# A change to a kernel

A Trainium2 kernel in Tile for eight cores. Each change is traced through the code before it is run; then its result is given, and at the end why.

## The reference

~~~python
import numpy as np
import jax
import jax.numpy as jnp
def _softmax(x, axis=-1):
    return jax.nn.softmax(x, axis=axis)
def _gelu(x):
    return jax.nn.gelu(x, approximate=True)
def _silu(x):
    return jax.nn.silu(x)
def _sigmoid(x):
    return jax.nn.sigmoid(x)
def _layernorm(x, axis=-1, eps=1e-05):
    m = jnp.mean(x, axis=axis, keepdims=True)
    v = jnp.var(x, axis=axis, keepdims=True)
    return (x - m) / jnp.sqrt(v + eps)
def _scatter_add(tgt, idx, src, axis=0):
    return tgt.at[idx].add(src)
def _segment_sum(src, seg, n):
    return jax.ops.segment_sum(src, seg, n)
kernel_name = 'mk_adaln_d1_jaxref_r8_9bf67d'
def setup_float32(seed: int=0):
    np.random.seed(seed)
    _w = jnp.asarray
    def _L0_attn_setup():
        import jax, jax.numpy as jnp
        import numpy as np
        DMODEL = 256
        HEADS = 16
        DHEAD = DMODEL // HEADS
        key = jax.random.key(0)
        ks = jax.random.split(key, 9)
        s = 0.02
        x = jax.random.normal(ks[0], (4, 256, DMODEL), dtype=jnp.float32)
        Wq = jax.random.normal(ks[1], (DMODEL, DMODEL), dtype=jnp.float32) * s
        bq = jax.random.normal(ks[2], (DMODEL,), dtype=jnp.float32) * s
        Wk = jax.random.normal(ks[3], (DMODEL, DMODEL), dtype=jnp.float32) * s
        bk = jax.random.normal(ks[4], (DMODEL,), dtype=jnp.float32) * s
        Wv = jax.random.normal(ks[5], (DMODEL, DMODEL), dtype=jnp.float32) * s
        bv = jax.random.normal(ks[6], (DMODEL,), dtype=jnp.float32) * s
        Wo = jax.random.normal(ks[7], (DMODEL, DMODEL), dtype=jnp.float32) * s
        bo = jax.random.normal(ks[8], (DMODEL,), dtype=jnp.float32) * s
        return {'x': x, 'Wq': Wq, 'bq': bq, 'Wk': Wk, 'bk': bk, 'Wv': Wv, 'bv': bv, 'Wo': Wo, 'bo': bo}
    _L0_attn_in = _L0_attn_setup()
    def _L0_ffn_setup():
        import jax, jax.numpy as jnp
        import numpy as np
        NUM_EXPERTS = 8
        TOP_K = 2
        EMB = 256
        MLP = 512
        B, S = (4, 128)
        key = jax.random.key(0)
        ks = jax.random.split(key, 5)
        scale_x = 1.0
        return {'x': jax.random.normal(ks[0], (B, S, EMB), dtype=jnp.float32), 'gate_kernel': jax.random.normal(ks[1], (EMB, NUM_EXPERTS), dtype=jnp.float32) / np.sqrt(EMB), 'w0_kernel': jax.random.normal(ks[2], (NUM_EXPERTS, EMB, MLP), dtype=jnp.float32) / np.sqrt(EMB), 'w1_kernel': jax.random.normal(ks[3], (NUM_EXPERTS, EMB, MLP), dtype=jnp.float32) / np.sqrt(EMB), 'wo_kernel': jax.random.normal(ks[4], (NUM_EXPERTS, MLP, EMB), dtype=jnp.float32) / np.sqrt(MLP)}
    _L0_ffn_in = _L0_ffn_setup()
    _L0_c = _w((lambda *s: np.random.randn(*s).astype(np.float32) * 0.05)(4, 256))
    _L0_wmod = _w((lambda *s: np.random.randn(*s).astype(np.float32) * 0.05)(256, 6 * 256) * 256 ** (-0.5))
    _d = {'L0_attn_x': _L0_attn_in['x'], 'L0_attn_Wq': _L0_attn_in['Wq'], 'L0_attn_bq': _L0_attn_in['bq'], 'L0_attn_Wk': _L0_attn_in['Wk'], 'L0_attn_bk': _L0_attn_in['bk'], 'L0_attn_Wv': _L0_attn_in['Wv'], 'L0_attn_bv': _L0_attn_in['bv'], 'L0_attn_Wo': _L0_attn_in['Wo'], 'L0_attn_bo': _L0_attn_in['bo'], 'L0_ffn_gate_kernel': _L0_ffn_in['gate_kernel'], 'L0_ffn_w0_kernel': _L0_ffn_in['w0_kernel'], 'L0_ffn_w1_kernel': _L0_ffn_in['w1_kernel'], 'L0_ffn_wo_kernel': _L0_ffn_in['wo_kernel'], 'L0_c': _L0_c, 'L0_wmod': _L0_wmod}
    _x0 = _d['L0_attn_x']
    _d['L0_attn_x'] = jax.random.normal(jax.random.fold_in(jax.random.key(0), 1), (4, 256, 256), dtype=_x0.dtype)
    del _x0
    return _d
def reference_float32(L0_attn_x, L0_attn_Wq, L0_attn_bq, L0_attn_Wk, L0_attn_bk, L0_attn_Wv, L0_attn_bv, L0_attn_Wo, L0_attn_bo, L0_ffn_gate_kernel, L0_ffn_w0_kernel, L0_ffn_w1_kernel, L0_ffn_wo_kernel, L0_c, L0_wmod):
    def _L0_attn_ref(x, Wq, bq, Wk, bk, Wv, bv, Wo, bo):
        import jax, jax.numpy as jnp
        import numpy as np
        DMODEL = 256
        HEADS = 16
        DHEAD = DMODEL // HEADS
        b, l, _ = x.shape
        q = (x @ Wq + bq).reshape(b, l, HEADS, DHEAD)
        k = (x @ Wk + bk).reshape(b, l, HEADS, DHEAD)
        v = (x @ Wv + bv).reshape(b, l, HEADS, DHEAD)
        a = jnp.einsum('blhd,bLhd->bhlL', q, k) * (1.0 / DHEAD)
        a = jax.nn.softmax(a, axis=-1)
        prefinal = jnp.einsum('bhlL,bLhd->blhd', a, v)
        out = prefinal.reshape(b, l, HEADS * DHEAD) @ Wo + bo
        return out
    def _L0_ffn_ref(x, gate_kernel, w0_kernel, w1_kernel, wo_kernel):
        import jax, jax.numpy as jnp
        import numpy as np
        NUM_EXPERTS = 8
        TOP_K = 2
        EMB = 256
        MLP = 512
        B, S = (4, 128)
        gate_logits = jnp.einsum('bsd,de->bse', x, gate_kernel)
        top_k_weights, top_k_indices = jax.lax.top_k(gate_logits, TOP_K)
        top_k_weights = jax.nn.softmax(top_k_weights.astype(jnp.float32), axis=-1).astype(x.dtype)
        one_hot = jax.nn.one_hot(top_k_indices, NUM_EXPERTS, dtype=x.dtype)
        combine = jnp.einsum('bsk,bske->bse', top_k_weights, one_hot)
        h0 = jnp.einsum('bsd,edm->bsem', x, w0_kernel)
        h1 = jnp.einsum('bsd,edm->bsem', x, w1_kernel)
        inter = jax.nn.silu(h0) * h1
        out = jnp.einsum('bse,bsem,emd->bsd', combine, inter, wo_kernel)
        return out
    x = L0_attn_x
    mod = (_silu(L0_c) @ L0_wmod).reshape(L0_c.shape[0], 6, 1, -1)
    sa, ca, ga, sb, cb, gb = (mod[:, 0], mod[:, 1], mod[:, 2], mod[:, 3], mod[:, 4], mod[:, 5])
    ga = (2 * (ga >= 0) - 1) * jnp.maximum(jnp.abs(ga), 0.25)
    gb = (2 * (gb >= 0) - 1) * jnp.maximum(jnp.abs(gb), 0.25)
    h = _layernorm(x, axis=-1) * (1 + ca) + sa
    x = x + ga * _L0_attn_ref(h, L0_attn_Wq, L0_attn_bq, L0_attn_Wk, L0_attn_bk, L0_attn_Wv, L0_attn_bv, L0_attn_Wo, L0_attn_bo)
    h = _layernorm(x, axis=-1) * (1 + cb) + sb
    x = x + gb * _L0_ffn_ref(h, L0_ffn_gate_kernel, L0_ffn_w0_kernel, L0_ffn_w1_kernel, L0_ffn_wo_kernel)
    return x
_drawn_inputs = setup_float32
def setup_float32(seed=0):
    import zlib
    import numpy as np
    out = dict(_drawn_inputs(seed))
    spreads = {}
    factors = {'L0_attn_Wq': 8.0,
     'L0_attn_bq': 8.0,
     'L0_attn_Wk': 8.0,
     'L0_attn_bk': 8.0,
     'L0_attn_Wv': 8.0,
     'L0_attn_bv': 8.0,
     'L0_attn_Wo': 8.0,
     'L0_attn_bo': 7.72}
    for name, (base, spread) in spreads.items():
        noise = np.random.default_rng([zlib.crc32(name.encode()), seed]).standard_normal(out[name].shape)
        drawn = base * np.exp(spread * noise) if base else spread * noise
        out[name] = jnp.asarray(drawn.astype(out[name].dtype))
    for name, factor in factors.items():
        out[name] = (out[name] * factor).astype(out[name].dtype)
    return out
def setup_inputs():
    return {k: jnp.asarray(v).astype(jnp.bfloat16) for k, v in setup_float32(0).items()}
def reference(**inputs):
    out = reference_float32(**{k: v.astype(jnp.float32) for k, v in inputs.items()})
    return jax.tree.map(lambda v: v.astype(jnp.bfloat16), out)
~~~

## The kernel

This version passes the check below.

~~~python
import concourse.bass as bass
from concourse import mybir
from concourse.libnrt import (
    PhysicalAddress,
    get_dma_mask_from_physical,
    logical_to_physical_core_id,
)
AF = mybir.ActivationFunctionType
ALU = mybir.AluOpType
AX = mybir.AxisListType
ET = mybir.EngineType
BF = mybir.dt.bfloat16
F32 = mybir.dt.float32
N_EXPERTS = 8
N_DENSE = 2
CAP = 64
BANK = 2048
def input_shard_spec():
    batch = ("core_a", "core_b")
    return {"L0_attn_x": (batch, None, None), "L0_c": (batch, None)}
def kernel(tc, ins, outs):
    nc = tc.nc
    with (
        tc.sbuf_pool(name="sb", bufs=1) as sb,
        tc.psum_pool(name="ps", bufs=1) as ps,
        nc.allow_non_contiguous_dma(reason="bias and condition columns"),
        nc.allow_low_precision(reason="bf16 operands"),
    ):
        every = sb.tile([128, 8, 256], BF, name="every")
        with tc.manual_schedule(engines={ET.PE, ET.DVE, ET.Activation, ET.SP, ET.Pool}):
            mine, spid = compute(tc, nc, sb, ps, ins, outs)
        gather(tc, nc, every, mine, spid, outs[0])
def gather(tc, nc, every, mine, spid, out):
    with tc.collective(replica_groups=[list(range(8))], shared_outs=[every[:]], sems=1) as cc:
        (recv,) = cc.sems
        for arm in tc.SwitchCoreId([ET.Pool], n=256):
            rank = arm.logical % 8
            me = int(arm) % 128
            core = lambda r: logical_to_physical_core_id(arm.logical - rank + r, arm.node_id_4, trn_type="TRN2")
            if rank == 0:
                cc.wait_entry_barrier(synchronizes=[])
                total = sum(bin(get_dma_mask_from_physical(core(r), me)).count("1") for r in range(1, 8))
                cc.wait_inc(recv, total, acquire=[every[:]])
            else:
                pa = PhysicalAddress.from_phys(core(0))
                cc.remote_dma(
                    every[:, rank, :], mine[:], remote_sem=recv, pid=pa.pnc, routing_id=pa.rid,
                    dma_engine_mask=get_dma_mask_from_physical(me, core(0)),
                )
    o_view = out.rearrange("b (h p) d -> p (b h) d", p=128)
    nc.scalar.dma_start(out=o_view[:, 0, :], in_=mine[:])
    nc.sync.dma_start(out=o_view[:, 1:8, :], in_=every[:, 1:8, :], cond=spid == 0)
def rsqrt(act, out, var, tmp, eps):
    act.activation(tmp, var, AF.Ln, bias=eps)
    act.activation(out, tmp, AF.Exp, scale=-0.5)
def compute(tc, nc, sb, ps, ins, outs):
    pe, dve, act, pool = nc.tensor, nc.vector, nc.scalar, nc.gpsimd
    def bank(name, shape, b, dtype=F32):
        return ps.tile(shape, dtype, name=name, offset=b * BANK)
    def tile(name, shape, dtype=BF):
        return sb.tile(shape, dtype, name=name)
    x, c, wmod = ins["L0_attn_x"], ins["L0_c"], ins["L0_wmod"]
    x_sb = tile("x_sb", [128, 2, 256])
    nc.sync.dma_start(out=x_sb[:], in_=x[0].rearrange("(t p) d -> p t d", p=128))
    cT = tile("cT", [128, 2])
    act.dma_start(out=cT[:], in_=c[0].rearrange("(k p) -> p k", p=128))
    act.preload_act_table_set("natural_log_exp_and_others")
    wm = tile("wm", [128, 2, 1536])
    wm_src = wmod.rearrange("(k p) n -> p k n", p=128)
    def load_mod(lo, hi):
        nc.sync.dma_start(out=wm[:, :, lo:hi], in_=wm_src[:, :, lo:hi])
    def load_w(name):
        t = tile("w" + name, [128, 2, 256])
        nc.sync.dma_start(out=t[:], in_=ins["L0_attn_W" + name].rearrange("(k p) n -> p k n", p=128))
        return t
    bpad = tile("bpad", [1, 2, 16, 32])
    brow = tile("brow", [1, 256])
    def load_bpad(i, name):
        pool.dma_start(out=bpad[:, i, :, 0:16], in_=ins["L0_attn_b" + name].rearrange("(h j) -> h j", j=16).unsqueeze(0))
    warm = tile("warm", [128, 512])
    dve.memset(warm[:], 0.0)
    wq_pad = tile("wq_pad", [128, 2, 16, 32])
    wk_pad = tile("wk_pad", [128, 2, 16, 32])
    mpad = tile("mpad", [128, 4, 2, 4, 32])
    v_sb = tile("v_sb", [128, 2, 16, 17])
    one = tile("one", [1, 128])
    bvrow = tile("bvrow", [128, 256])
    dve.memset(bpad[:, :, :, 16:32], 0.0)
    dve.memset(bpad[:, 1, :, 16:17], 1.0)
    dve.memset(one[:], 1.0)
    dve.memset(wk_pad[:], 0.0)
    dve.memset(wq_pad[:], 0.0)
    onef = tile("onef", [128, 1], F32)
    pool.memset(onef[:], 1.0)
    eps = tile("eps", [128, 1], F32)
    pool.memset(eps[:], 1e-5)
    load_bpad(1, "k")
    load_bpad(0, "q")
    ident = tile("ident", [128, 128])
    pool.memset(ident[:], 1.0)
    pool.affine_select(
        out=ident[:], in_=ident[:], compare_op=ALU.is_equal, fill=0.0, base=0,
        pattern=[[-1, 128]], channel_multiplier=1,
    )
    pool.memset(v_sb[:, :, :, 16:17], 1.0)
    pool.memset(bvrow[:].bitcast(F32), 0.0)
    ppid = pe.partition_id()
    load_mod(0, 512)
    wk = load_w("k")
    wq = load_w("q")
    wv = load_w("v")
    nc.sync.dma_start(out=bvrow[0:1, :], in_=ins["L0_attn_bv"][:].unsqueeze(0))
    load_mod(512, 768)
    load_mod(768, 1280)
    load_mod(1280, 1536)
    wo = load_w("o")
    gate = tile("gate", [128, 2, 8])
    w0s, w1s, wos = ([tile(f"{n}_{e}", [128, k, m]) for e in range(N_EXPERTS)] for n, k, m in (("w0", 2, 512), ("w1", 2, 512), ("wo", 4, 256)))
    def load_e(n, t, e):
        nc.sync.dma_start(out=t[e][:], in_=ins[f"L0_ffn_{n}_kernel"][e].rearrange("(k p) n -> p k n", p=128))
    for es in ((0,), (1,), (2, 3), (4, 5), (6, 7)):
        for e in es:
            load_e("w0", w0s, e)
            load_e("w1", w1s, e)
        for e in es:
            load_e("wo", wos, e)
    spid = nc.sync.partition_id()
    def warm_up(b, n, cols=512):
        w_ps = bank(f"warm_ps{b}", [128, 512], b)
        for _ in range(n):
            pe.matmul(w_ps[:, 0:cols], warm[:, 0:128], warm[:, 0:cols], start=True, stop=True)
    warm_up(7, 6)
    cth = tile("cth", [128, 2], F32)
    sc = tile("sc", [128, 2])
    act.activation(cth[:], cT[:], AF.Exp, scale=-1.0)
    st1 = tile("st1", [128, 2, 6], F32)
    mv1 = tile("mv1", [128, 2, 2], F32)
    ve1 = tile("ve1", [128, 2], F32)
    rs1 = tile("rs1", [128, 2], F32)
    dve.bn_stats(st1[:, 0, :], x_sb[:, 0, :])
    dve.bn_stats(st1[:, 1, :], x_sb[:, 1, :])
    dve.bn_aggr(mv1[:, 0, :], st1[:, 0, :])
    dve.bn_aggr(mv1[:, 1, :], st1[:, 1, :])
    rsqrt(act, rs1[:], mv1[:, :, 1], ve1[:], eps[:])
    xc = tile("xc", [128, 2, 256])
    dg = tile("dg", [128, 2, 128])
    pool.tensor_scalar(xc[:, 1, :], x_sb[:, 1, :], mv1[:, 1, 0:1], None, op0=ALU.subtract)
    dve.tensor_scalar_add(cth[:], cth[:], 1.0)
    dve.reciprocal(cth[:], cth[:])
    dve.scalar_tensor_tensor(sc[:], cth[:], 2.0, cT[:], op0=ALU.mult, op1=ALU.mult)
    dve.tensor_scalar(xc[:, 0, :], x_sb[:, 0, :], mv1[:, 0, 0:1], None, op0=ALU.subtract)
    for t in range(2):
        dve.tensor_scalar(dg[:, t, :], ident[:], rs1[:, t : t + 1], None, op0=ALU.mult)
    sc_bc = tile("sc_bc", [128, 2, 128])
    pool.tensor_copy(sc_bc[:], sc[:].unsqueeze(2).broadcast_to([128, 2, 128]))
    pool.memset(mpad[:].rearrange("p i j h q -> p (i j h q)").bitcast(F32), 0.0)
    tri = tile("tri", [128, 128])
    slot = tile("slot", [128, CAP], F32)
    iota8 = tile("iota8", [128, 8], F32)
    pool.iota(iota8[:], pattern=[[1, 8]], base=0, channel_multiplier=0, allow_small_or_imprecise_dtypes=True)
    pool.memset(tri[:], 1.0)
    pool.affine_select(
        out=tri[:], in_=tri[:], compare_op=ALU.is_ge, fill=0.0, base=0, pattern=[[1, 128]], channel_multiplier=-1,
    )
    pool.iota(slot[:], pattern=[[1, CAP]], base=1, channel_multiplier=0, allow_small_or_imprecise_dtypes=True)
    pool.dma_start(out=brow[:], in_=ins["L0_attn_bo"][:].unsqueeze(0))
    pool.dma_start(out=gate[:], in_=ins["L0_ffn_gate_kernel"].rearrange("(k p) n -> p k n", p=128))
    modT_ps = bank("modT_ps", [128, 12], 0)
    def mod_cols(dst, j0, j1):
        for j in range(j0, j1):
            for k in range(2):
                pe.matmul(dst[:, j - j0 : j - j0 + 1], wm[:, k, j * 128 : j * 128 + 128], sc[:, k : k + 1], start=k == 0, stop=k == 1)
    mod_cols(modT_ps, 0, 4)
    modT = tile("modT", [128, 4], F32)
    act.mul(modT[:, 0:2], modT_ps[:, 0:2], 0.5)
    act.activation(modT[:, 2:4], modT_ps[:, 2:4], AF.Identity, scale=0.5, bias=onef[:])
    dve.tensor_copy(wk_pad[:, :, :, 0:16], wk[:].rearrange("p k (h j) -> p k h j", j=16))
    dve.tensor_copy(wq_pad[:, :, :, 0:16], wq[:].rearrange("p k (h j) -> p k h j", j=16))
    hT = tile("hT", [128, 2, 256])
    hT_ps = [bank(f"hT_ps{k}", [128, 256], 2 + k) for k in range(2)]
    for t in range(2):
        for k in (1, 0):
            pe.matmul(hT_ps[k][:, t * 128 : t * 128 + 128], xc[:, t, k * 128 : k * 128 + 128], dg[:, t, :], start=True, stop=True)
    act.activation(hT[:, 1, :], hT_ps[1][:], AF.Identity, scale=modT[:, 3:4], bias=modT[:, 1:2])
    dve.tensor_scalar(hT[:, 0, :], hT_ps[0][:], modT[:, 2:3], modT[:, 0:1], op0=ALU.mult, op1=ALU.add)
    own = bass.ds((ppid % 2) * 128, 128)
    q_ps = [bank(f"q_ps{u}", [128, 2, 128], 1 + 3 * u) for u in range(2)]
    k_ps = [bank(f"k_ps{ch}", [128, 256], b) for ch, b in enumerate((2, 3, 5, 6))]
    q_sb = tile("q_sb", [128, 4, 128])
    k_sb = tile("k_sb", [128, 4, 256])
    def head_cols(w, k, ch):
        return w[:, k, ch * 4 : ch * 4 + 4, :].rearrange("p h j -> p (h j)")
    def bias_row(b, ch):
        return bpad[:, b, ch * 4 : ch * 4 + 4, :].rearrange("o h j -> o (h j)")
    qkb = tile("qkb", [128, 2, 4], F32)
    for b in range(2):
        for ch in range(4):
            pe.matmul(modT_ps[:, 4 + 4 * b + ch : 5 + 4 * b + ch], bias_row(b, ch), one[:, 0:1], start=True, stop=True)
    dve.tensor_copy(qkb[:].rearrange("p b c -> p (b c)"), modT_ps[:, 4:12])
    pe.matmul(q_ps[0][:], warm[:, 0:128], warm[:, 0:256], start=True, stop=False, skip_group_check=True)
    for ch in range(2):
        pe.matmul(q_ps[0][:, ch, :], bias_row(0, ch), one[:, 0:128], start=False, stop=False, skip_group_check=True)
    graw = tile("graw", [128, 2, 256], F32)
    gs = tile("gs", [128, 2, 256], F32)
    gt = tile("gt", [128, 2, 256], F32)
    g = tile("g", [128, 2, 256], F32)
    wo_ga = tile("wo_ga", [128, 2, 256])
    bo_ga = tile("bo_ga", [1, 256])
    def gate_cols(g_ps, j):
        for k in range(2):
            pe.matmul(g_ps, sc_bc[:, k, :], wm[:, k, j * 256 : j * 256 + 256], start=k == 0, stop=k == 1)
    def clamp(i, parts):
        if 0 in parts:
            pool.tensor_scalar(gs[:, i, :], graw[:, i, :], 0.0, 0.5, op0=ALU.is_ge, op1=ALU.subtract)
            pool.tensor_mul(gt[:, i, :], graw[:, i, :], gs[:, i, :])
        if 1 in parts:
            pool.tensor_scalar(gt[:, i, :], gt[:, i, :], 0.125, 4.0, op0=ALU.max, op1=ALU.mult)
        if 2 in parts:
            pool.tensor_mul(g[:, i, :], gt[:, i, :], gs[:, i, :])
    def q_proj(u):
        for j in range(2):
            for k in (1, 0):
                pe.matmul(
                    q_ps[u][:, j, :], head_cols(wq_pad, k, 2 * u + j), hT[:, k, own],
                    start=u == 1 and k == 1, stop=k == 0, skip_group_check=u == 0,
                )
    def q_copy(u):
        if u == 0:
            act.copy(q_sb[:, 0:2, :], q_ps[0][:])
        else:
            for j in range(2):
                act.activation(q_sb[:, 2 + j, :], q_ps[1][:, j, :], AF.Identity, bias=qkb[:, 0, 2 + j : 3 + j])
    def k_proj(ch):
        for k in (1, 0):
            pe.matmul(k_ps[ch][:], head_cols(wk_pad, k, ch), hT[:, k, :], start=k == 1, stop=k == 0)
    def k_copy(ch):
        if ch % 2 == 0:
            dve.tensor_scalar_add(k_sb[:, ch, :], k_ps[ch][:], qkb[:, 1, ch : ch + 1])
        else:
            act.activation(k_sb[:, ch, :], k_ps[ch][:], AF.Identity, bias=qkb[:, 1, ch : ch + 1])
    q_proj(0)
    k_proj(0)
    k_proj(1)
    q_copy(0)
    k_copy(0)
    k_copy(1)
    q_proj(1)
    k_proj(2)
    q_copy(1)
    k_copy(2)
    s_ps = [bank(f"s_ps{i}", [128, 2, 2, 256], 2 * i) for i in range(2)]
    def scores(u, order=[(j, gr) for j in range(2) for gr in range(4)]):
        for j, gr in order:
            ch = 2 * u + j
            r = slice(32 * gr, 32 * gr + 32)
            pe.matmul(s_ps[2 * u + gr // 2][:, gr % 2, j, :], q_sb[r, ch, :], k_sb[r, ch, :], start=True, stop=True)
    scores(0, [(0, 0), (0, 1), (0, 2), (1, 0), (1, 1), (0, 3), (1, 2), (1, 3)])
    k_proj(3)
    k_copy(3)
    v_ps = bank("v_ps", [128, 2, 256], 4)
    for t in range(2):
        for k in range(2):
            pe.matmul(v_ps[:, t, :], hT[:, k, t * 128 : t * 128 + 128], wv[:, k, :], start=k == 0, stop=False)
        pe.matmul(v_ps[:, t, :], tri[:], bvrow[:], start=False, stop=True)
    act.copy(v_sb[:, :, :, 0:16], v_ps[:].rearrange("p t (h j) -> p t h j", j=16))
    g0_ps = bank("g0_ps", [128, 256], 7)
    gate_cols(g0_ps[:], 2)
    qm = tile("qm", [128, 4, 128])
    pT = tile("pT", [128, 4, 2, 2, 2, 128])
    att = tile("att", [128, 2, 128])
    attT = tile("attT", [128, 2, 128])
    rsum = tile("rsum", [128, 4, 2, 2], F32)
    def row_max(i):
        s = i % 2
        m_out = mpad[:, i, :, 2 * s : 2 * s + 2, 16].rearrange("p j g -> p g j")
        dve.tensor_reduce(m_out, s_ps[i][:], axis=AX.X, op=ALU.max, negate=True)
    qm_args = {}
    m_banks = (6, 2, 4, 1)
    m_ps = {}
    def warm_into(t, n):
        for _ in range(n):
            pe.matmul(t, warm[:, 0:128], warm[:, 0:256], start=True, stop=True, skip_group_check=True)
    def shift_q(i, warmth=0):
        u = i // 2
        m_ps[i] = bank(f"m_ps{i}", [128, 2, 128], m_banks[i])
        warm_into(m_ps[i][:], warmth)
        pe.matmul(m_ps[i][:], ident[:], q_sb[:, 2 * u : 2 * u + 2, :], start=True, stop=False, skip_group_check=True)
    def shift_m(i):
        u, s = i // 2, i % 2
        for j in range(2):
            pe.matmul(m_ps[i][:, j, :], mpad[:, i, j].rearrange("p h j -> p (h j)"), ident[:], start=False, stop=True, skip_group_check=True)
        half = slice(64 * s, 64 * s + 64)
        qm_args[i] = qm[half, 2 * u : 2 * u + 2, :], m_ps[i][half]
    def shifted(i):
        u, s = i // 2, i % 2
        st = bank(f"st_ps{i}", [128, 2, 2, 2, 128], 2 * i)
        for j in range(2):
            ch = 2 * u + j
            for kc in range(2):
                for gg in range(2):
                    gr = 2 * s + gg
                    r = slice(32 * gr, 32 * gr + 32)
                    pe.matmul(st[:, gg, j, kc, :], k_sb[r, ch, kc * 128 : kc * 128 + 128], qm[r, ch, :], start=True, stop=True)
        return st
    def probs(i, st):
        act.activation(pT[:, i], st[:], AF.Exp, scale=1.0 / 16.0)
    o_ps = {}
    def weighted(i):
        u, s = i // 2, i % 2
        o_ps[i] = bank(f"o_ps{i}", [128, 2, 2, 17], 2 * i)
        for j in range(2):
            for gg in range(2):
                h = (2 * u + j) * 4 + 2 * s + gg
                for kc in range(2):
                    pe.matmul(o_ps[i][:, j, gg, :], pT[:, i, gg, j, kc, :], v_sb[:, kc, h, :], start=kc == 0, stop=kc == 1)
    def normalize(i):
        u, s = i // 2, i % 2
        dve.reciprocal(rsum[:, i], o_ps[i][:, :, :, 16])
        a = att[:, u, :].rearrange("p (j s g d) -> p j s g d", j=2, s=2, g=2)[:, :, s]
        dve.tensor_mul(a, o_ps[i][:, :, :, 0:16], rsum[:, i].unsqueeze(3).broadcast_to([128, 2, 2, 16]))
    t_ps = {}
    def att_bias(u):
        dve.tensor_copy(attT[:, u, :], t_ps[u][:])
    def att_transpose(u, bias=True):
        t_ps[u] = bank(f"t_ps{u}", [128, 128], 4 * u, BF)
        pe.transpose(t_ps[u][:], att[:, u, :], ident[:])
        if bias:
            att_bias(u)
    def exp(i, st, j):
        flat = "p g j c q -> p (g j c q)"
        cols = slice(0, 384) if j == 0 else slice(384, 1024)
        act.activation(pT[:, i].rearrange(flat)[:, cols], st[:].rearrange(flat)[:, cols], AF.Exp, scale=1.0 / 16.0)
    row_max(0)
    row_max(1)
    shift_q(0, 1)
    shift_m(0)
    act.copy(*qm_args[0])
    act.mul(graw[:, 0, :], g0_ps[:], 0.5)
    clamp(0, (0, 1, 2))
    pool.tensor_mul(wo_ga[:], wo[:], g[:, 0, :].unsqueeze(1).broadcast_to([128, 2, 256]))
    pool.tensor_mul(bo_ga[:], brow[:], g[0:1, 0, :])
    s_ps.append(bank("s_ps2", [128, 2, 2, 256], 4))
    scores(1, [(0, 0), (0, 1), (1, 0), (1, 1)])
    row_max(2)
    s0 = shifted(0)
    exp(0, s0, 0)
    shift_q(1)
    shift_m(1)
    act.copy(*qm_args[1])
    s_ps.append(bank("s_ps3", [128, 2, 2, 256], 6))
    scores(1, [(0, 2), (0, 3), (1, 2), (1, 3)])
    row_max(3)
    exp(0, s0, 1)
    s1 = shifted(1)
    shift_q(2)
    shift_m(2)
    exp(1, s1, 0)
    act.copy(*qm_args[2])
    exp(1, s1, 1)
    weighted(0)
    shift_q(3, 2)
    shift_m(3)
    s2 = shifted(2)
    probs(2, s2)
    dve.tensor_copy(*qm_args[3])
    normalize(0)
    x1 = bank("x1", [128, 256], 3)
    warm_into(x1[:], 1)
    s3 = shifted(3)
    warm_into(x1[:], 3)
    g1_ps = bank("g1_ps", [128, 256], 1)
    gate_cols(g1_ps[:], 5)
    pe.matmul(x1[:], ident[:], x_sb[:, bass.ds(ppid % 2, 1), :].rearrange("p o d -> p (o d)"), start=True, stop=False)
    weighted(1)
    normalize(1)
    probs(3, s3)
    weighted(2)
    normalize(2)
    rows_ps = bank("rows_ps", [128, 2, 256], 5)
    gate_cols(rows_ps[:, 0, :], 4)
    weighted(3)
    att_transpose(0, False)
    gate_cols(rows_ps[:, 1, :], 3)
    pe.matmul(x1[:], one[:], bo_ga[:], start=False, stop=False)
    normalize(3)
    att_bias(0)
    att_transpose(1)
    pe.matmul(x1[:], attT[:, 0, :], wo_ga[:, 0, :], start=False, stop=False)
    pe.matmul(x1[:], attT[:, 1, :], wo_ga[:, 1, :], start=False, stop=True)
    act.mul(graw[:, 1, :], g1_ps[:], 0.5)
    scale2 = tile("scale2", [128, 256], F32)
    shift2 = tile("shift2", [128, 256], F32)
    shift_b = tile("shift_b", [1, 256])
    act.activation(scale2[:], rows_ps[:, 0, :], AF.Identity, scale=0.5, bias=onef[:])
    act.mul(shift_b[:], rows_ps[0:1, 1, :], 0.5)
    act.mul(shift2[:], rows_ps[:, 1, :], 0.5)
    st2 = tile("st2", [128, 6], F32)
    mv2 = tile("mv2", [128, 2], F32)
    ve2 = tile("ve2", [128, 1], F32)
    rs2 = tile("rs2", [128, 1], F32)
    dve.bn_stats(st2[:], x1[:])
    dve.bn_aggr(mv2[:], st2[:])
    rsqrt(act, rs2[:], mv2[:, 1:2], ve2[:], eps[:])
    xc2 = tile("xc2", [128, 256])
    dg2 = tile("dg2", [128, 128])
    h2T = tile("h2T", [128, 2, 128])
    def center2(k):
        d = slice(k * 128, k * 128 + 128)
        dve.scalar_tensor_tensor(xc2[:, d], x1[:, d], mv2[:, 0:1], scale2[:, d], op0=ALU.subtract, op1=ALU.mult)
    center2(0)
    center2(1)
    dve.tensor_scalar(dg2[:], ident[:], rs2[:], None, op0=ALU.mult)
    h2_ps = [bank(f"h2_ps{k}", [128, 128], 2 * k) for k in range(2)]
    def shift_row(dst, k, w):
        pe.matmul(dst, shift_b[:, k * 128 : k * 128 + 128], one[:, 0:w], start=True, stop=False, skip_group_check=True)
    warm_up(7, 4)
    for k in (1, 0):
        shift_row(h2_ps[k][:], k, 128)
    warm_up(7, 1)
    for k in (0, 1):
        pe.matmul(h2_ps[k][:], xc2[:, k * 128 : k * 128 + 128], dg2[:], start=False, stop=True, skip_group_check=True)
    act.copy(h2T[:, 1, :], h2_ps[1][:])
    dve.tensor_copy(h2T[:, 0, :], h2_ps[0][:])
    h2 = tile("h2", [128, 256])
    dve.scalar_tensor_tensor(h2[:], xc2[:], rs2[:], shift2[:], op0=ALU.mult, op1=ALU.add)
    junk = tile("junk", [128, 1], F32)
    act.activation(junk[:], onef[:], AF.Silu)
    x1_sb = tile("x1_sb", [128, 256], F32)
    gb = g[:, 1, :]
    clamp(1, (0, 1, 2))
    h_banks = ((4, 5), (6, 7))
    its = {}
    hs = {}
    def ffn_in(name, banks, parts, which=(0, 1), ms=range(4)):
        if name not in hs:
            hs[name] = [bank(f"{n}_{name}", [128, 4, 128], b) for n, b in zip(("h0", "h1"), banks)]
        for i in which:
            h, ws = hs[name][i], (w0s, w1s)[i]
            for e, src, cols in parts:
                for m in ms:
                    for k in range(2):
                        pe.matmul(h[:, m, cols], ws[e][:, k, m * 128 : m * 128 + 128], src[:, k, cols], start=k == 0, stop=k == 1)
    def gated(name):
        h0, h1 = hs[name]
        s0 = tile(f"s0_{name}", [128, 4, 128])
        its[name] = tile(f"it_{name}", [128, 4, 128])
        act.activation(s0[:], h0[:], AF.Silu)
        dve.tensor_mul(its[name][:], s0[:], h1[:])
    everyone = slice(0, 128)
    halves = (slice(0, CAP), slice(CAP, 2 * CAP))
    acc = tile("acc", [128, 256], F32)
    cw = tile("cw", [128, 8], F32)
    mine = tile("mine", [128, 256])
    def dense_in(e, *part):
        ffn_in(f"d{e}", h_banks[e % 2], [(e, h2T, everyone)], *part)
    def dense_out(y):
        for m in range(4):
            pe.matmul(y[:], its["d0"][:, m, :], wos[0][:, m, :], start=m == 0, stop=m == 3)
    def weigh_dense():
        act.activation(cw1_bc[:], ident[:], AF.Identity, scale=0.0, bias=cw[:, 1:2])
        w_ps = bank("w_ps", [128, 128], 1)
        pe.matmul(w_ps[:], cw1_bc[:], ident[:], start=True, stop=True)
        return w_ps
    def put_dense(i):
        for m in range(4):
            pe.matmul(
                mo[:, i, 0:128], it1w[:, m, :], wog[:, m, i * 128 : i * 128 + 128],
                start=False, stop=False, skip_group_check=True,
            )
    def gate_wo(ms):
        for m in ms:
            pool.tensor_mul(wog[:, m, :], wos[1][:, m, :], gb)
    l_ps = bank("l_ps", [128, 8], 1)[:]
    count_ps = bank("count_ps", [128, 16], 0)
    cum_ps, cnt_ps = count_ps[:, 0:8], count_ps[0:1, 8:16]
    top = tile("top", [128, 8], F32)
    idx = tile("idx", [128, 8], mybir.dt.uint32)
    idf = tile("idf", [128, 2], F32)
    dl = tile("dl", [128, 1], F32)
    th = tile("th", [128, 1], F32)
    w12 = tile("w12", [128, 2], F32)
    cw2 = tile("cw2", [128, 8], F32)
    mask = tile("mask", [128, 8])
    pos = tile("pos", [128, 8], F32)
    most = tile("most", [1, 1], F32)
    flag = tile("flag", [1, 1], mybir.dt.int32)
    def pair_of(p):
        e = N_DENSE + 2 * p
        return e, e + 1
    n_pairs = (N_EXPERTS - N_DENSE) // 2
    pick = [tile(f"pick_{p}", [128, 128]) for p in range(n_pairs)]
    pickw = [tile(f"pickw_{p}", [128, 128]) for p in range(n_pairs)]
    seen = tile("seen", [1, 1], F32)
    wog = tile("wog", [128, 4, 256])
    cw1_bc = tile("cw1_bc", [128, 128])
    it1w = tile("it1w", [128, 4, 128])
    xs = tile("xs", [128, n_pairs, 2, 128])
    putT = tile("putT", [128, n_pairs, 128])
    def pick_slots(eng, p):
        for e, cols in zip(pair_of(p), halves):
            eng.tensor_scalar(pick[p][:, cols], slot[:], pos[:, e : e + 1], None, op0=ALU.is_equal)
    def take(ps_):
        t_ps = bank(f"take_{ps_[0]}", [128, len(ps_), 2, 128], 1 if 0 in ps_ else 3)
        for i, p in enumerate(ps_):
            for k in range(2):
                pe.matmul(t_ps[:, i, k, :], h2[:, k * 128 : k * 128 + 128], pick[p][:], start=True, stop=True)
        return t_ps
    def taken(ps_, t_ps):
        for i, p in enumerate(ps_):
            act.copy(xs[:, p], t_ps[:, i])
    def turn():
        for p in range(n_pairs):
            pe.matmul(turn_ps[:, p * 128 : p * 128 + 128], pickw[p][:], ident[:], start=True, stop=True)
        act.copy(putT[:].rearrange("q p t -> q (p t)"), turn_ps[:, 0 : n_pairs * 128])
    def weigh_slots(eng, p):
        for e, cols in zip(pair_of(p), halves):
            eng.tensor_scalar(pickw[p][:, cols], slot[:], pos[:, e : e + 1], cw[:, e : e + 1], op0=ALU.is_equal, op1=ALU.mult)
    def pair_in(p, *part):
        ffn_in(f"p{p}", h_banks[p % 2], [(e, xs[:, p], cols) for e, cols in zip(pair_of(p), halves)], *part)
    ys = tile("ys", [128, n_pairs, 256])
    def pair_out(p, banks, n):
        for i, b in enumerate(banks):
            y = bank(f"yp_{p}_{i}", [128, n], b)
            d = slice(i * n, i * n + n)
            for m in range(4):
                for e, rows in zip(pair_of(p), halves):
                    pe.matmul(y[rows, :], its[f"p{p}"][:, m, rows], wos[e][:, m, d], start=m == 0, stop=m == 3)
            dve.tensor_mul(ys[:, p, d], y[:], gb[:, d])
    def put(p, which=(0, 1)):
        for i in which:
            pe.matmul(
                mo[:, i, 0:128], putT[:, p, :], ys[:, p, i * 128 : i * 128 + 128],
                start=p == 0, stop=p == n_pairs - 1, skip_group_check=True,
            )
    def overflow():
        over = tile("over", [128, 8], F32)
        acc2 = tile("acc2", [128, 256], F32)
        dve.tensor_scalar(over[:], pos[:], float(CAP), None, op0=ALU.is_gt)
        dve.tensor_mul(over[:], over[:], cw[:])
        dve.memset(acc2[:], 0.0)
        for e in range(N_DENSE, N_EXPERTS):
            ffn_in(f"o{e}", h_banks[1], [(e, h2T, everyone)])
            gated(f"o{e}")
            y = bank(f"yo_{e}", [128, 256], 0)
            for m in range(4):
                pe.matmul(y[:], its[f"o{e}"][:, m, :], wos[e][:, m, :], start=m == 0, stop=m == 3)
            dve.scalar_tensor_tensor(acc2[:], y[:], over[:, e : e + 1], acc2[:], op0=ALU.mult, op1=ALU.add)
        dve.tensor_mul(acc2[:], acc2[:], gb)
        dve.tensor_add(acc[:], acc[:], acc2[:])
    gate_wo((0, 1))
    for k in range(2):
        pe.matmul(l_ps, h2T[:, k, :], gate[:, k, :], start=k == 0, stop=k == 1)
    dve.max(top[:], l_ps)
    dve.tensor_scalar(mask[:], l_ps, top[:, 1:2], None, op0=ALU.is_ge)
    dense_in(0, (0,))
    dense_in(0, (1,), range(1))
    pe.matmul(cum_ps, tri[:], mask[:], start=True, stop=True)
    pe.matmul(cnt_ps, tri[:, 127:128], mask[:], start=True, stop=True)
    dense_in(0, (1,), range(1, 4))
    dve.max_index(idx[:], top[:], l_ps)
    dve.tensor_sub(dl[:], top[:, 0:1], top[:, 1:2])
    dve.tensor_copy(idf[:], idx[:, 0:2])
    dve.tensor_mul(pos[:], cum_ps, mask[:])
    pick_slots(dve, 0)
    for p in range(1, n_pairs):
        pick_slots(pool, p)
    gate_wo((2, 3))
    dve.tensor_reduce(most[:], cnt_ps[:, N_DENSE:], axis=AX.X, op=ALU.max)
    gated("d0")
    act.activation(th[:], dl[:], AF.Tanh, scale=0.5)
    act.copy(x1_sb[:], x1[:])
    dense_in(1, (0,))
    taken((0,), take((0,)))
    dense_in(1, (1,))
    dve.tensor_scalar(w12[:, 0:1], th[:], 0.5, 0.5, op0=ALU.mult, op1=ALU.add)
    dve.tensor_scalar(w12[:, 1:2], th[:], -0.5, 0.5, op0=ALU.mult, op1=ALU.add)
    dve.tensor_copy(flag[:], most[:])
    dve.tensor_scalar(cw[:], iota8[:], idf[:, 0:1], w12[:, 0:1], op0=ALU.is_equal, op1=ALU.mult)
    gated("d1")
    dve.tensor_scalar(cw2[:], iota8[:], idf[:, 1:2], w12[:, 1:2], op0=ALU.is_equal, op1=ALU.mult)
    dve.tensor_add(cw[:], cw[:], cw2[:])
    weigh_slots(pool, 0)
    weigh_slots(pool, 1)
    pair_in(0, (0,))
    t12 = take((1, 2))
    pair_in(0, (1,))
    gated("p0")
    taken((1, 2), t12)
    y_0 = bank("y_0", [128, 256], 0)
    dense_out(y_0)
    dve.scalar_tensor_tensor(acc[:], y_0[:], cw[:, 0:1], gb, op0=ALU.mult, op1=ALU.mult)
    weigh_slots(dve, 2)
    pool.tensor_add(acc[:], acc[:], x1_sb[:])
    pair_in(1, (0,))
    w_ps = weigh_dense()
    pair_in(1, (1,))
    dve.tensor_mul(it1w[:], its["d1"][:], w_ps[:].unsqueeze(1).broadcast_to([128, 4, 128]))
    gated("p1")
    pair_in(2)
    gated("p2")
    turn_ps = bank("turn_ps", [128, n_pairs * 128], 3)
    turn()
    pair_out(0, (0,), 256)
    mo = bank("mo", [128, 2, 512], 2)
    pair_out(1, (1,), 256)
    pair_out(2, (6, 7), 128)
    for i in range(2):
        put(0, (i,))
        put_dense(i)
        put(1, (i,))
        put(2, (i,))
    dve.tensor_copy(seen[:], acc[0:1, 0:1])
    most_rv = nc.values_load(
        flag[0:1, 0:1], engines=(ET.PE, ET.DVE, ET.Activation), min_val=0, max_val=128,
        skip_runtime_bounds_check_because="a count of the tokens of one expert",
    )
    with tc.If(most_rv > CAP):
        overflow()
    dve.tensor_add(mine[:].rearrange("p (i d) -> p i d", i=2), mo[:, :, 0:128], acc[:].rearrange("p (i d) -> p i d", i=2))
    return mine, spid
~~~

## The check

Each version is built for the chip and then run in the instruction-level simulator with its race detector on. The run must end, and the outputs must be finite and agree with the reference within bounds. A version can fail by a data race, a semaphore race, a deadlock, NaN or inf, wrong values, a read of memory that it has not written, or a refusal by the build. The simulator fills memory that was never written with NaN and refuses most reads of bytes that still belong to an earlier tile. Tile gives a tile its slot at its first write; tiles of one tag take their slots in the order in which the code first writes them, while other ready work may be reordered; a deadlock over slots is found when the kernel is built.

## Change 1, to the kernel above

~~~diff
--- before.py
+++ after.py
@@ -12,7 +12,7 @@
 BF = mybir.dt.bfloat16
 F32 = mybir.dt.float32
 N_EXPERTS = 8
-N_DENSE = 2
+N_DENSE = 1
 CAP = 64
 BANK = 2048
 def input_shard_spec():
@@ -96,6 +96,7 @@
     pool.memset(eps[:], 1e-5)
     load_bpad(1, "k")
     load_bpad(0, "q")
+    pool.memset(bvrow[:].bitcast(F32), 0.0)
     ident = tile("ident", [128, 128])
     pool.memset(ident[:], 1.0)
     pool.affine_select(
@@ -103,7 +104,6 @@
         pattern=[[-1, 128]], channel_multiplier=1,
     )
     pool.memset(v_sb[:, :, :, 16:17], 1.0)
-    pool.memset(bvrow[:].bitcast(F32), 0.0)
     ppid = pe.partition_id()
     load_mod(0, 512)
     wk = load_w("k")
@@ -422,13 +422,12 @@
     act.copy(h2T[:, 1, :], h2_ps[1][:])
     dve.tensor_copy(h2T[:, 0, :], h2_ps[0][:])
     h2 = tile("h2", [128, 256])
-    dve.scalar_tensor_tensor(h2[:], xc2[:], rs2[:], shift2[:], op0=ALU.mult, op1=ALU.add)
     junk = tile("junk", [128, 1], F32)
     act.activation(junk[:], onef[:], AF.Silu)
     x1_sb = tile("x1_sb", [128, 256], F32)
     gb = g[:, 1, :]
     clamp(1, (0, 1, 2))
-    h_banks = ((4, 5), (6, 7))
+    h_banks = ((7, 0), (4, 5), (6, 7))
     its = {}
     hs = {}
     def ffn_in(name, banks, parts, which=(0, 1), ms=range(4)):
@@ -451,25 +450,28 @@
     acc = tile("acc", [128, 256], F32)
     cw = tile("cw", [128, 8], F32)
     mine = tile("mine", [128, 256])
-    def dense_in(e, *part):
-        ffn_in(f"d{e}", h_banks[e % 2], [(e, h2T, everyone)], *part)
+    def dense_in(*part):
+        ffn_in("d0", (4, 5), [(0, h2T, everyone)], *part)
+    def lone_in():
+        h_s = bank("h_s", [128, 2, 4, CAP], 6)
+        for i, ws in enumerate((w0s, w1s)):
+            for m in range(4):
+                for k in range(2):
+                    pe.matmul(h_s[:, i, m], ws[1][:, k, m * 128 : m * 128 + 128], xs_s[:, k], start=k == 0, stop=k == 1)
+        return h_s
+    def lone_gated(h_s):
+        s0 = tile("s0_s", [128, 4, CAP])
+        act.activation(s0[:], h_s[:, 0], AF.Silu)
+        dve.tensor_mul(it_s[:], s0[:], h_s[:, 1])
+    def lone_out():
+        y = bank("y_s", [128, 128], 0)
+        for m in range(4):
+            for i, rows in enumerate(halves):
+                pe.matmul(y[rows, :], it_s[:, m, :], wos[1][:, m, i * 128 : i * 128 + 128], start=m == 0, stop=m == 3)
+        dve.tensor_mul(ys_s[:], y[:], gb_s[:])
     def dense_out(y):
         for m in range(4):
             pe.matmul(y[:], its["d0"][:, m, :], wos[0][:, m, :], start=m == 0, stop=m == 3)
-    def weigh_dense():
-        act.activation(cw1_bc[:], ident[:], AF.Identity, scale=0.0, bias=cw[:, 1:2])
-        w_ps = bank("w_ps", [128, 128], 1)
-        pe.matmul(w_ps[:], cw1_bc[:], ident[:], start=True, stop=True)
-        return w_ps
-    def put_dense(i):
-        for m in range(4):
-            pe.matmul(
-                mo[:, i, 0:128], it1w[:, m, :], wog[:, m, i * 128 : i * 128 + 128],
-                start=False, stop=False, skip_group_check=True,
-            )
-    def gate_wo(ms):
-        for m in ms:
-            pool.tensor_mul(wog[:, m, :], wos[1][:, m, :], gb)
     l_ps = bank("l_ps", [128, 8], 1)[:]
     count_ps = bank("count_ps", [128, 16], 0)
     cum_ps, cnt_ps = count_ps[:, 0:8], count_ps[0:1, 8:16]
@@ -488,35 +490,36 @@
         e = N_DENSE + 2 * p
         return e, e + 1
     n_pairs = (N_EXPERTS - N_DENSE) // 2
+    pick_s = tile("pick_s", [128, CAP])
+    pickw_s = tile("pickw_s", [128, 2, CAP])
+    xs_s = tile("xs_s", [128, 2, CAP])
+    it_s = tile("it_s", [128, 4, CAP])
+    ys_s = tile("ys_s", [128, 128])
+    gb_s = tile("gb_s", [128, 128])
     pick = [tile(f"pick_{p}", [128, 128]) for p in range(n_pairs)]
     pickw = [tile(f"pickw_{p}", [128, 128]) for p in range(n_pairs)]
     seen = tile("seen", [1, 1], F32)
-    wog = tile("wog", [128, 4, 256])
-    cw1_bc = tile("cw1_bc", [128, 128])
-    it1w = tile("it1w", [128, 4, 128])
     xs = tile("xs", [128, n_pairs, 2, 128])
-    putT = tile("putT", [128, n_pairs, 128])
+    putT = tile("putT", [128, n_pairs + 1, 128])
     def pick_slots(eng, p):
         for e, cols in zip(pair_of(p), halves):
             eng.tensor_scalar(pick[p][:, cols], slot[:], pos[:, e : e + 1], None, op0=ALU.is_equal)
-    def take(ps_):
-        t_ps = bank(f"take_{ps_[0]}", [128, len(ps_), 2, 128], 1 if 0 in ps_ else 3)
-        for i, p in enumerate(ps_):
-            for k in range(2):
-                pe.matmul(t_ps[:, i, k, :], h2[:, k * 128 : k * 128 + 128], pick[p][:], start=True, stop=True)
-        return t_ps
-    def taken(ps_, t_ps):
-        for i, p in enumerate(ps_):
-            act.copy(xs[:, p], t_ps[:, i])
+    def take_lone():
+        for k in range(2):
+            pe.matmul(take_a[:, 0, k * CAP : k * CAP + CAP], h2[:, k * 128 : k * 128 + 128], pick_s[:], start=True, stop=True)
+    def take(t_ps, p):
+        for k in range(2):
+            pe.matmul(t_ps[:, k, :], h2[:, k * 128 : k * 128 + 128], pick[p][:], start=True, stop=True)
     def turn():
         for p in range(n_pairs):
-            pe.matmul(turn_ps[:, p * 128 : p * 128 + 128], pickw[p][:], ident[:], start=True, stop=True)
-        act.copy(putT[:].rearrange("q p t -> q (p t)"), turn_ps[:, 0 : n_pairs * 128])
+            pe.matmul(turn_ps[:, p], pickw[p][:], ident[:], start=True, stop=True)
+        pe.matmul(turn_ps[:, n_pairs], pickw_s[:].rearrange("t i q -> t (i q)"), ident[:], start=True, stop=True)
+        act.copy(putT[:], turn_ps[:])
     def weigh_slots(eng, p):
         for e, cols in zip(pair_of(p), halves):
             eng.tensor_scalar(pickw[p][:, cols], slot[:], pos[:, e : e + 1], cw[:, e : e + 1], op0=ALU.is_equal, op1=ALU.mult)
     def pair_in(p, *part):
-        ffn_in(f"p{p}", h_banks[p % 2], [(e, xs[:, p], cols) for e, cols in zip(pair_of(p), halves)], *part)
+        ffn_in(f"p{p}", h_banks[p], [(e, xs[:, p], cols) for e, cols in zip(pair_of(p), halves)], *part)
     ys = tile("ys", [128, n_pairs, 256])
     def pair_out(p, banks, n):
         for i, b in enumerate(banks):
@@ -539,7 +542,7 @@
         dve.tensor_mul(over[:], over[:], cw[:])
         dve.memset(acc2[:], 0.0)
         for e in range(N_DENSE, N_EXPERTS):
-            ffn_in(f"o{e}", h_banks[1], [(e, h2T, everyone)])
+            ffn_in(f"o{e}", h_banks[2], [(e, h2T, everyone)])
             gated(f"o{e}")
             y = bank(f"yo_{e}", [128, 256], 0)
             for m in range(4):
@@ -547,66 +550,76 @@
             dve.scalar_tensor_tensor(acc2[:], y[:], over[:, e : e + 1], acc2[:], op0=ALU.mult, op1=ALU.add)
         dve.tensor_mul(acc2[:], acc2[:], gb)
         dve.tensor_add(acc[:], acc[:], acc2[:])
-    gate_wo((0, 1))
+    for i, rows in enumerate(halves):
+        pool.tensor_copy(gb_s[rows, :], gb[rows, i * 128 : i * 128 + 128])
     for k in range(2):
         pe.matmul(l_ps, h2T[:, k, :], gate[:, k, :], start=k == 0, stop=k == 1)
     dve.max(top[:], l_ps)
     dve.tensor_scalar(mask[:], l_ps, top[:, 1:2], None, op0=ALU.is_ge)
-    dense_in(0, (0,))
-    dense_in(0, (1,), range(1))
+    dve.scalar_tensor_tensor(h2[:], xc2[:], rs2[:], shift2[:], op0=ALU.mult, op1=ALU.add)
+    dense_in((0,), range(3))
     pe.matmul(cum_ps, tri[:], mask[:], start=True, stop=True)
     pe.matmul(cnt_ps, tri[:, 127:128], mask[:], start=True, stop=True)
-    dense_in(0, (1,), range(1, 4))
+    dense_in((0,), range(3, 4))
+    dve.tensor_mul(pos[:], cum_ps, mask[:])
+    dve.tensor_scalar(pick_s[:], slot[:], pos[:, 1:2], None, op0=ALU.is_equal)
+    pick_slots(dve, 0)
+    for p in range(1, n_pairs):
+        pick_slots(pool, p)
+    dve.tensor_reduce(most[:], cnt_ps[:, N_DENSE:], axis=AX.X, op=ALU.max)
+    dense_in((1,), range(3))
+    take_a = bank("take_a", [128, 3, 128], 2)
+    take_lone()
+    dense_in((1,), range(3, 4))
+    take(take_a[:, 1:3], 0)
+    gated("d0")
+    act.copy(xs_s[:].rearrange("p k q -> p (k q)"), take_a[:, 0])
+    act.copy(xs[:, 0], take_a[:, 1:3])
+    h_s = lone_in()
     dve.max_index(idx[:], top[:], l_ps)
     dve.tensor_sub(dl[:], top[:, 0:1], top[:, 1:2])
     dve.tensor_copy(idf[:], idx[:, 0:2])
-    dve.tensor_mul(pos[:], cum_ps, mask[:])
-    pick_slots(dve, 0)
-    for p in range(1, n_pairs):
-        pick_slots(pool, p)
-    gate_wo((2, 3))
-    dve.tensor_reduce(most[:], cnt_ps[:, N_DENSE:], axis=AX.X, op=ALU.max)
-    gated("d0")
     act.activation(th[:], dl[:], AF.Tanh, scale=0.5)
     act.copy(x1_sb[:], x1[:])
-    dense_in(1, (0,))
-    taken((0,), take((0,)))
-    dense_in(1, (1,))
+    lone_gated(h_s)
     dve.tensor_scalar(w12[:, 0:1], th[:], 0.5, 0.5, op0=ALU.mult, op1=ALU.add)
     dve.tensor_scalar(w12[:, 1:2], th[:], -0.5, 0.5, op0=ALU.mult, op1=ALU.add)
     dve.tensor_copy(flag[:], most[:])
     dve.tensor_scalar(cw[:], iota8[:], idf[:, 0:1], w12[:, 0:1], op0=ALU.is_equal, op1=ALU.mult)
-    gated("d1")
     dve.tensor_scalar(cw2[:], iota8[:], idf[:, 1:2], w12[:, 1:2], op0=ALU.is_equal, op1=ALU.mult)
     dve.tensor_add(cw[:], cw[:], cw2[:])
     weigh_slots(pool, 0)
     weigh_slots(pool, 1)
     pair_in(0, (0,))
-    t12 = take((1, 2))
+    take_b = bank("take_b", [128, 2, 2, 128], 3)
+    take(take_b[:, 0], 1)
+    take(take_b[:, 1], 2)
     pair_in(0, (1,))
     gated("p0")
-    taken((1, 2), t12)
-    y_0 = bank("y_0", [128, 256], 0)
+    act.copy(xs[:, 1], take_b[:, 0])
+    act.copy(xs[:, 2], take_b[:, 1])
+    y_0 = bank("y_0", [128, 256], 1)
     dense_out(y_0)
     dve.scalar_tensor_tensor(acc[:], y_0[:], cw[:, 0:1], gb, op0=ALU.mult, op1=ALU.mult)
     weigh_slots(dve, 2)
+    dve.tensor_scalar(
+        pickw_s[:], slot[:].unsqueeze(1).broadcast_to([128, 2, CAP]), pos[:, 1:2], cw[:, 1:2], op0=ALU.is_equal, op1=ALU.mult,
+    )
     pool.tensor_add(acc[:], acc[:], x1_sb[:])
-    pair_in(1, (0,))
-    w_ps = weigh_dense()
-    pair_in(1, (1,))
-    dve.tensor_mul(it1w[:], its["d1"][:], w_ps[:].unsqueeze(1).broadcast_to([128, 4, 128]))
+    pair_in(1)
     gated("p1")
     pair_in(2)
     gated("p2")
-    turn_ps = bank("turn_ps", [128, n_pairs * 128], 3)
+    turn_ps = bank("turn_ps", [128, n_pairs + 1, 128], 3)
     turn()
-    pair_out(0, (0,), 256)
+    lone_out()
+    pair_out(0, (1,), 256)
     mo = bank("mo", [128, 2, 512], 2)
-    pair_out(1, (1,), 256)
+    pair_out(1, (4,), 256)
     pair_out(2, (6, 7), 128)
     for i in range(2):
         put(0, (i,))
-        put_dense(i)
+        pe.matmul(mo[:, i, 0:128], putT[halves[i], n_pairs, :], ys_s[halves[i], :], start=False, stop=False, skip_group_check=True)
         put(1, (i,))
         put(2, (i,))
     dve.tensor_copy(seen[:], acc[0:1, 0:1])
~~~

### Trace

1. The hunks in order.
 - `N_DENSE` 2 to 1, so `n_pairs` is 7 // 2 = 3 with pairs (2·p+1, 2·p+2).
 - The `bvrow` memset moves earlier on Pool.
 - The `h2` write moves after `mask`.
 - `h_banks` becomes ((7,0),(4,5),(6,7)).
 - `dense_in` uses banks 4, 5. `lone_in/lone_gated/lone_out` are added (bank 6, bank 0).
 - `weigh_dense`, `put_dense` and `gate_wo` go.
 - New tiles `pick_s, pickw_s, xs_s, it_s, ys_s, gb_s`; `putT` gets 4 blocks.
 - `take` writes `take_a` (bank 2) and `take_b` (bank 3). `turn_ps` becomes [128,4,128] in bank 3.
 - Overflow uses h_banks[2].
 - The main sequence is reordered; `y_0` moves to bank 1, `pair_out(1)` to bank 4.

2. Does `pair_of` still match? `e = N_DENSE + 2 * p` gives (1,2), (3,4), (5,6) for p = 0, 1, 2. The lone expert is written with index 1: `ws[1][...]`, `wos[1]`, `pos[:, 1:2]`, `cw[:, 1:2]`. Then expert 1 would be computed twice and expert 7 never. Is `pair_of` altered in the diff? The hunk header `@@ -488,35 +490,36 @@` begins with context lines `e = N_DENSE + 2 * p` and `return e, e + 1`, unchanged. `def pair_of(p):` stands just before, unaltered. So the question is whether anything compensates.

3. Trace expert 1. `pick_s` selects slots of `pos[:, 1:2]`; `lone_in` uses w0s[1], w1s[1]; `pickw_s` is weighted by cw[:,1]; `turn` transposes it into putT[:, 3, :]; the final matmul adds putT[halves[i],3] times ys_s[halves[i]] into `mo[:, i]`. Pair 0: `pick_slots(dve, 0)` takes e = 1 for cols 0:64 and e = 2 for 64:128; `ffn_in` with w0s[1], w0s[2]; `pair_out(0)` with wos[1], wos[2]; `weigh_slots(pool, 0)` with cw[:,1], cw[:,2]. `put(0)` adds expert 1 again. Expert 7 would be reached only through `pair_of(3)`, but p stops at 2, since `n_pairs = 7 // 2 = 3`. Overflow covers e = 1..7, yet only positions above CAP. So tokens routed to expert 7 lose its contribution, and tokens routed to 1 receive it twice.

4. How large is that in the output? About 1/8 of the top-2 picks go to each expert, 2·128/8 = 32 tokens of 128 per core for expert 7 and similarly for expert 1. gb has magnitude at least 0.25 and the expert output is of order a few tenths; the error is about 0.25 × 0.5 × that, around 0.05 against outputs of order 1. The reference scale is dominated by x. The check's bound is not printed. A missing expert in a quarter of the rows is far above bf16 rounding, so a wrong value is likely to be seen.

5. Is the start of `mo` sound? `put(0,(i,))` has start=True for p == 0, writing all of `mo[:, i, 0:128]`, bank 2 for i = 0 and bank 3 for i = 1 (512 F32 = 2 KiB each). The lone matmul with start=False accumulates: K = 64 at partitions 0:64 or 64:128 for both operands, equal on both. These groups are in order on PE, which completes matmuls in program order. `mo` spans bank 3 where `turn_ps` lived; `act.copy(putT...)` reads it before, and `put` needs putT, so the order follows by data.

6. PSUM overlaps with earlier owners.
 - take_a in bank 2: h2_ps[1] sits there (2·k), and `act.copy(h2T[:, 1, :], h2_ps[1][:])` precedes `l_ps` through h2T. `[128,3,128]` F32 is 1536 bytes, which fits.
 - bank 3: x1 is read by `act.copy(x1_sb[:], x1[:])` and `center2`, both before take_b in program order.
 - bank 1: l_ps is read by `dve.max_index` before `y_0`; pair_out(0) follows the `acc` read of y_0.
 - bank 0: count_ps is read by `pos` and `most`, ahead of p0's h1; `y_s` then follows `gated("p0")`.
 - bank 7: warm_ps7 has no readers; then h0_p0, then h1_p2, after `gated("p0")`.
 - bank 6: h_s, [128,2,4,64] F32 = 2048 bytes, exactly one bank; p2's h0 follows `lone_gated`.
 - banks 4, 5: d0, then p1, then bank 4 for yp_1_0 after `gated("p1")`.
 Tile tracks dependencies between these tiles; each old reader stands earlier in the code than the new first writer, so no slot cycle appears.

7. Are operands of the lone path written? `xs_s` is copied from take_a[:,0], [128,128] viewed flat as k q = 128, written by `take_lone` in two 64-column blocks. `pick_s` is written by DVE before. `it_s` is written by `lone_gated` with one PSUM input, `h_s[:, 1]`. `ys_s` = y (PSUM) times gb_s, whose two halves Pool writes from `gb` after `clamp(1)`. Pool reads SBUF only. `y[rows, :]` with lhsT it_s[:, m, :] of 64 columns lands at partition 0 or 64, both legal column positions.

8. Interleaved groups in `lone_out`: for each m, both halves start at m = 0 and stop at m = 3 in different quadrants; the PSUM page says groups in different quadrants of one bank are independent. `pair_out` has that same shape of disjoint quadrants.

9. Moved lines. `bvrow` memset still precedes the load of its row 0. `h2` moved to after `mask` but before `take_lone`; it reads xc2, rs2, shift2, all written earlier. `pickw_s` takes `slot` with a broadcast, [128,2,64], two pointer scalars both F32. `cnt_ps[:, N_DENSE:]` gives 7 columns.

10. Recheck of step 2, as the verdict turns on it. Could `e = N_DENSE + 2 * p` have meant 2, 4, 6 with the lone at 1? That needs N_DENSE = 2; the first hunk sets 1, and no later hunk resets it. The overflow loop `range(N_DENSE, N_EXPERTS)` and `cnt_ps[:, N_DENSE:]` do fit 1, but the pair formula does not. Expert 7's w0s[7], w1s[7], wos[7] are then read only inside `overflow()`.

11. Weighing. No hazard, slot cycle, unwritten read or illegal operand appears in the changed lines. One fault holds on every schedule: expert 1 is counted twice and expert 7 is left out of the main path. All values stay finite. The forecast is a run that ends and then disagrees with the reference; the remaining doubt is how wide the unprinted bounds are against an error in about a quarter to a half of the rows.

Verdict before the run: it gives wrong values (chance of passing: 5 in 100).

### Result

The version gave wrong values.

~~~text
AssertionError: relative error 5.741862e-02 > 2e-2
assert 0.057418624807999356 < 0.02
~~~

## Trying a fix

Steps 2, 3 and 10 found this fault: with `N_DENSE` at 1, `pair_of` repeats expert 1 and leaves expert 7 out. That misrouted share fits the relative error 0.0574 against the bound 0.02. The pairs must start after the lone expert.

~~~diff
--- before.py
+++ after.py
@@ -488,5 +488,5 @@
     flag = tile("flag", [1, 1], mybir.dt.int32)
     def pair_of(p):
-        e = N_DENSE + 2 * p
+        e = N_DENSE + 1 + 2 * p
         return e, e + 1
     n_pairs = (N_EXPERTS - N_DENSE) // 2
~~~

The pairs become (2,3), (4,5), (6,7), so with dense expert 0 and lone expert 1 each of the eight is added once. `n_pairs` stays 3, no tile or bank changes, and `overflow()` still covers experts 1 to 7. The remaining risk is a slip in the lone path that the first error hid, but the halves of `ys_s`, `gb_s` and `putT` agree when recounted. A pass is likely. Chance of passing: 92 in 100.

The patched version passed the check.

The pass confirms the patch as a cure: the pairs now start after the lone expert, so experts 2 to 7 go through `pair_of`, expert 1 through the lone path and expert 0 through the dense one. It gives up no overlap and no part of the change. The run compares values within bounds and tests no hunk alone, and the patched version was not run on a chip. No other place needs mending.

## Why change 1 failed

The rule that decides the case is that the main path serves each expert once. It comes from the reference, whose `combine` holds one weight per token and expert, and from the code, which adds one term per path into `acc` or `mo`.

Before the change `N_DENSE` was 2 and experts 0 and 1 were both dense, so `pair_of` rightly began at `N_DENSE`. A chip would compute the same wrong sum.

The trace in hindsight. Steps 2, 3 and 10 are the deciding ones, and they hold. The recounts agree: three pairs, 2·128/8 = 32 tokens on average, 2048 bytes for `h_s`, seven columns of `cnt_ps`.

The size in step 4, about 0.05, was a guess against a bound not printed then. Step 6 leaned on the builder for ordering between bank owners; the patched version ran without a reported race, but that is the simulator only.

To carry over. When a change alters how the experts are split between paths, list from the formulas the experts that each path serves, and confirm that each token's share of each expert is added exactly once. An expert may stand in two paths if they take different tokens, as `overflow()` does with positions above `CAP`.
